# A change to a kernel

A Trainium2 kernel in Tile. Each change is traced through the code before it is run; then its result is given, and at the end why.

## The inputs

From the reference program:

~~~python
kernel_name = 'mk_cond_resid_d2_seqx_r2_6e4bb0'
_drawn_inputs = setup_inputs
def setup_inputs(seed: int=0):
    np.random.seed(seed)
    _w = jnp.asarray
    def _rec_inputs():
        import jax
        import jax.numpy as jnp
        _rk = jax.random.key(seed)
        x = -1.528e-05 + 0.9999 * jax.random.normal(jax.random.fold_in(_rk, 1), (128, 128, 512), jnp.float32)
        _lenS = 128 - jax.random.randint(jax.random.fold_in(_rk, 7), (128,), 0, max(1, 128 // 4) + 1, jnp.int32)
        _lenS2 = 128 - jax.random.randint(jax.random.fold_in(_rk, 8), (128,), 0, max(1, 128 // 4) + 1, jnp.int32)
        cond_1024 = -0.00608245 + 1.00131 * jax.random.normal(jax.random.fold_in(_rk, 11), (128, 512), jnp.float32)
        return (x, cond_1024)
    x, cond_1024 = _rec_inputs()
    def _L0_cond_setup():
        import jax, jax.numpy as jnp
        import numpy as np
        LATENT = 512
        key = jax.random.key(seed)
        k1, k2, k3, k4 = jax.random.split(key, 4)
        B, T, D = (64, 256, LATENT)
        h_t = jax.random.normal(k1, (B, D), dtype=jnp.float32)
        z = jax.random.normal(k2, (B, T, D), dtype=jnp.float32)
        bound = 1.0 / np.sqrt(2 * D)
        W = jax.random.uniform(k3, (D, 2 * D), minval=-bound, maxval=bound, dtype=jnp.float32)
        b = jax.random.uniform(k4, (D,), minval=-bound, maxval=bound, dtype=jnp.float32)
        alpha = jnp.full((D,), 0.1, dtype=jnp.float32)
        return {'h_t': h_t, 'z': z, 'W': W, 'b': b, 'alpha': alpha}
    _L0_cond_all = _L0_cond_setup()
    _L0_cond_in = {k: v for k, v in _L0_cond_all.items() if k in ('W', 'b', 'alpha')}
    del _L0_cond_all
    def _L1_cond_setup():
        import jax, jax.numpy as jnp
        import numpy as np
        N, T, D, H = (64, 256, 512, 512)
        key = jax.random.key(seed)
        k1, k2, k3, k4 = jax.random.split(key, 4)
        x = jax.random.normal(k1, (N, T, D), dtype=jnp.float32)
        h0 = jax.random.normal(k2, (N, H), dtype=jnp.float32)
        Wx = jax.random.normal(k3, (D, H), dtype=jnp.float32) / jnp.sqrt(jnp.float32(D))
        Wh = jax.random.normal(k4, (H, H), dtype=jnp.float32) / jnp.sqrt(jnp.float32(H))
        b = jnp.zeros((H,), dtype=jnp.float32)
        return {'x': x, 'h0': h0, 'Wx': Wx, 'Wh': Wh, 'b': b}
    _L1_cond_all = _L1_cond_setup()
    _L1_cond_in = {k: v for k, v in _L1_cond_all.items() if k in ('Wx', 'Wh', 'b')}
    del _L1_cond_all
    return {'x': x, 'cond_1024': cond_1024, 'L0_cond_W': _L0_cond_in['W'], 'L0_cond_b': _L0_cond_in['b'], 'L0_cond_alpha': _L0_cond_in['alpha'], 'L1_cond_Wx': _L1_cond_in['Wx'], 'L1_cond_Wh': _L1_cond_in['Wh'], 'L1_cond_b': _L1_cond_in['b']}
def setup_inputs(seed=0):
    import zlib
    import numpy as np
    out = dict(_drawn_inputs(seed))
    spreads = {'L0_cond_alpha': (0.10000000149011612, 0.6), 'L1_cond_b': (0.0, 0.1)}
    factors = {'L0_cond_b': 26.719}
    for name, (base, spread) in spreads.items():
        noise = np.random.default_rng([zlib.crc32(name.encode()), seed]).standard_normal(out[name].shape)
        drawn = base * np.exp(spread * noise) if base else spread * noise
        out[name] = jnp.asarray(drawn.astype(out[name].dtype))
    for name, factor in factors.items():
        out[name] = (out[name] * factor).astype(out[name].dtype)
    return out
~~~

## The kernel

This version passes the check below.

~~~python
from contextlib import ExitStack
import concourse.bass as bass
import concourse.tile as tile
from concourse import mybir
from concourse._compat import with_exitstack
F32 = mybir.dt.float32
AF = mybir.ActivationFunctionType
ALU = mybir.AluOpType
@with_exitstack
def kernel_body(
    ctx: ExitStack,
    tc: tile.TileContext,
    x: bass.AP,
    cond: bass.AP,
    w0: bass.AP,
    b0: bass.AP,
    alpha: bass.AP,
    wx1: bass.AP,
    wh1: bass.AP,
    b1: bass.AP,
    out: bass.AP,
):
    nc = tc.nc
    N, T, D = x.shape
    P = 128
    C = D // P
    Q = 4
    S = 32
    G = 4
    H = G // 2
    NG = T // G
    LAG = 2 * G
    assert N == P and D == Q * C * S and T % G == 0
    const = ctx.enter_context(tc.tile_pool(name="const", bufs=1))
    xpool = ctx.enter_context(tc.tile_pool(name="xpool", bufs=6))
    opool = ctx.enter_context(tc.tile_pool(name="opool", bufs=3))
    tpool = ctx.enter_context(tc.tile_pool(name="tpool", bufs=5))
    spool = ctx.enter_context(tc.tile_pool(name="spool", bufs=1))
    cpool = ctx.enter_context(tc.tile_pool(name="cpool", bufs=2))
    hpool = ctx.enter_context(tc.tile_pool(name="hpool", bufs=2))
    work = ctx.enter_context(tc.tile_pool(name="work", bufs=2))
    psum = ctx.enter_context(tc.tile_pool(name="psum", bufs=1, space=bass.MemoryType.PSUM))
    plan = []
    def at(time, fn, *args):
        plan.append((time, len(plan), fn, args))
    STATE, PRODUCT = 3.57, 1.73
    def share(t):
        g, k = divmod(t, G)
        return (((), (), (), (5, 6)) if g == 0 else ((0, 1), (2, 3), (4, 5), (6,)))[k]
    start, clock = [], 24.3
    for t in range(T + LAG + 4):
        start.append(clock)
        g = t // G
        layers = (t < T) + (t >= LAG)
        groups = (g + 1 < NG) + (1 <= g <= NG)
        busy = STATE * layers + PRODUCT * len(share(t)) * groups + (STATE + 0.6 if t < G - 1 else 0.0)
        clock += max(busy, STATE + (3.0 if t < T else 0.7))
    x_in = {}
    x_view = x.rearrange("(a i) t (q r) -> t q i a r", i=S, q=Q)
    o_view = out.rearrange("(a i) t (q r) -> t q i a r", i=S, q=Q)
    both = (nc.sync, nc.scalar)
    def load_x(t, engines=(nc.sync,)):
        x_in[t] = xpool.tile([P, C, P], F32, tag="x", name=f"x_{t}")
        for q in range(Q):
            engines[q % len(engines)].dma_start(out=x_in[t][q * S : (q + 1) * S], in_=x_view[t, q])
    def store(t, o):
        for q in range(Q):
            engine = both[q % 2] if t == T - 1 else nc.sync
            engine.dma_start(out=o_view[t, q], in_=o[q * S : (q + 1) * S])
    w_in = {}
    def load_w0(h, name):
        view = w0.rearrange("(a i) (h q r) -> h q i a r", i=S, h=2, q=Q)[h]
        tile_ = tpool.tile([P, C, G, P], F32, tag="T", name=f"{name}_in")
        w_in[name] = tile_.rearrange("p a m r -> p (a m) r")
        for q in range(Q):
            both[q % 2].dma_start(out=w_in[name][q * S : (q + 1) * S], in_=view[q])
    def load_w1(w, name):
        view = w.rearrange("(q c j) n -> q j c n", q=Q, c=C)
        tile_ = tpool.tile([P, C, G, P], F32, tag="T", name=f"{name}_in")
        w_in[name] = tile_.rearrange("p c m r -> p c (m r)")
        for q in range(Q):
            nc.sync.dma_start(out=w_in[name][q * S : (q + 1) * S], in_=view[q])
    rows = const.tile([S, 3, S], F32, tag="rows", name="rows")
    turned = const.tile([S, 3, S], F32, tag="turned", name="turned")
    per_feature = const.tile([P, 3, C], F32, tag="per_feature", name="per_feature")
    leak = const.tile([P, C], F32, tag="leak", name="leak")
    cond_in = work.tile([P, C, P], F32, tag="s", name="cond_in")
    condT = const.tile([P, C, P], F32, tag="condT", name="condT")
    def load_small():
        nc.gpsimd.memset(rows, 0.0)
        for i, v in enumerate((b0, alpha, b1)):
            nc.gpsimd.dma_start(
                out=rows[: Q * C, i], in_=v.rearrange("(a j) -> a j", j=S)
            )
        cond_view = cond.rearrange("(a i) (q r) -> q i a r", i=S, q=Q)
        for q in range(Q):
            nc.gpsimd.dma_start(out=cond_in[q * S : (q + 1) * S], in_=cond_view[q])
    def small_vectors():
        nc.vector.transpose(turned, rows)
        for q in range(Q):
            nc.vector.tensor_copy(
                per_feature[q * S : (q + 1) * S], turned[:, :, q * C : (q + 1) * C]
            )
        nc.vector.tensor_scalar(leak, per_feature[:, 1], -1.0, 1.0, ALU.mult, ALU.add)
    def from_natural(dst, src):
        nc.vector.transpose(
            dst.rearrange("p c (a i) -> p c a i", i=S), src.rearrange("p a (c j) -> p c a j", j=S)
        )
    def to_natural(dst, src):
        nc.vector.transpose(
            dst.rearrange("p a (c j) -> p c a j", j=S), src.rearrange("p c (a i) -> p c a i", i=S)
        )
    def transpose_w0(w_T, name, kc):
        nc.vector.transpose(
            w_T[:, kc].rearrange("p m (q i) -> p m q i", i=S),
            w_in[name].rearrange("p (q m) (c j) -> p c m q j", q=Q, j=S)[:, kc],
        )
    def permute_w1(w_P, name, kc):
        nc.scalar.copy(
            w_P[:, kc].rearrange("p m (q j) -> p m q j", q=Q),
            w_in[name][:, kc].rearrange("p (q m j) -> p m q j", q=Q, m=C),
        )
    class Layer:
        def __init__(self, name, bias):
            self.name, self.bias = name, bias
            self.sums, self.kept, self.bank, self.pre, self.state = {}, {}, {}, {}, {}
            self.w = const.tile([P, C, C, P], F32, tag=f"w{name}", name=f"w{name}")
            self.wh = const.tile([P, C, C, P], F32, tag=f"wh{name}", name=f"wh{name}")
            self.right = {1: self.block(0, 0), 2: self.block(1, 0), 3: self.block(1, 1)}
            for i in (4, 5, 6, 7):
                self.right[i] = const.tile([P, 2, 2, P], F32, tag=f"w{name}{i}", name=f"w{name}{i}")
        def block(self, k, n):
            return self.w[:, 2 * k : 2 * k + 2, 2 * n : 2 * n + 2, :]
        def combine_weights(self, i, eng):
            r, b = self.right, self.block
            one, two = {
                5: (b(0, 1), b(0, 0)), 6: (b(1, 1), r[5]), 7: (b(1, 1), b(0, 1)), 4: (b(1, 0), r[6])
            }[i]
            eng.tensor_tensor(r[i], one, two, ALU.subtract)
        def act(self, g, i, k):
            return ring[g][:, 2 * k : 2 * k + 2, H * i : H * i + H, :]
        def add_up(self, g, i):
            n, a, s = self.name, lambda i, k: self.act(g, i, k), self.sums
            s[g, i] = spool.tile([P, 2, H, P], F32, tag=f"s{n}_{i}", name=f"s{n}_{g}_{i}")
            if i == 1:
                nc.gpsimd.tensor_tensor(s[g, i], a(1, 0), a(1, 1), ALU.add)
            else:
                one, two = {
                    2: (s[g, 1], a(0, 0)), 3: (a(0, 0), a(1, 0)), 4: (a(0, 1), s.get((g, 2)))
                }[i]
                nc.gpsimd.tensor_tensor(s[g, i], one, two, ALU.subtract)
        def left(self, g, i):
            if i in (1, 2, 4):
                return self.act(g, *{1: (0, 0), 2: (0, 1), 4: (1, 1)}[i])
            return self.sums[g, {5: 1, 6: 2, 7: 3, 3: 4}[i]]
        def multiply(self, g, i, tag, first):
            if first:
                self.bank[tag] = psum.tile(
                    [P, 2, H * P], F32, tag=f"ps{tag}{self.name}", name=f"ps{tag}{self.name}_{g}_{i}"
                )
            ps, a, w = self.bank[tag], self.left(g, i), self.right[i]
            for m in range(2):
                for c in range(2):
                    nc.tensor.matmul(
                        ps[:, m], w[:, c, m, :], a[:, c],
                        start=first and m == 0 and c == 0, stop=c == 1, skip_group_check=True,
                    )
        def evacuate(self, dst, tag, half):
            for m in range(2):
                f = 2 * half + m
                nc.scalar.activation(
                    dst[:, m].rearrange("p h b -> p (h b)"), self.bank[tag][:, m], AF.Identity,
                    bias=self.bias[:, f : f + 1],
                )
        def keep(self, g, i, tag, half):
            s = spool.tile([P, 2, H, P], F32, tag=f"k{self.name}_{i}", name=f"k{self.name}_{g}_{i}")
            self.evacuate(s, tag, half)
            self.kept[i] = s
        def result(self, g, i, half):
            self.pre[g, i, half] = cpool.tile(
                [P, 2, H, P], F32, tag=f"c{self.name}_{i}{half}", name=f"c{self.name}_{g}_{i}{half}",
                bufs=1 + i,
            )
            return self.pre[g, i, half]
        def add(self, g, i, half, tag, kept):
            flat = lambda s: s.rearrange("p m h b -> p m (h b)")
            nc.vector.tensor_tensor(
                flat(self.result(g, i, half)), self.bank[tag], flat(self.kept[kept]), ALU.add
            )
        def last(self, g):
            self.evacuate(self.result(g, 1, 0), "x", 0)
        def products(self, g, places, time):
            if not 0 <= g < NG:
                return time
            order = (
                (1, "x", True, self.keep, (g, "p1", "x", 0)),
                (5, "v", True, self.keep, (g, "p5", "v", 1)),
                (6, "x", False, self.keep, (g, "u2", "x", 1)),
                (3, "v", False, self.add, (g, 0, 1, "v", "u2")),
                (7, "x", False, self.add, (g, 1, 1, "x", "p5")),
                (2, "v", True, self.add, (g, 0, 0, "v", "p1")),
                (4, "x", False, self.last, (g,)),
            )
            for place in places:
                i, tag, first, fn, args = order[place]
                at(time, self.multiply, g, i, tag, first)
                time += PRODUCT
                at(time + 0.05, fn, *args)
            return time
        def from_inputs(self, t, half):
            g, k = divmod(t, G)
            return self.pre[g, k // H, half][:, :, k % H]
        def state_bank(self, t, half):
            self.state[t, half] = psum.tile(
                [P, 2, P], F32, tag=f"ps{half}{self.name}", name=f"ps{half}{self.name}_{t}"
            )
            return self.state[t, half]
        def seed(self, t, half):
            nc.scalar.copy(self.state_bank(t, half), self.from_inputs(t, half))
        def state_product(self, t, half, h):
            alone = (t, half) not in self.state
            ps = self.state_bank(t, half) if alone else self.state[t, half]
            for m in range(2):
                for c in range(C):
                    nc.tensor.matmul(
                        ps[:, m], self.wh[:, c, 2 * half + m, :], h[t - 1][:, c],
                        start=alone and m == 0 and c == 0, stop=c == C - 1, skip_group_check=True,
                    )
        def input_product(self, t):
            g, k = divmod(t, G)
            ps = [self.state_bank(t, half) for half in range(2)]
            for c in range(C):
                for m in range(C):
                    nc.tensor.matmul(
                        ps[m // 2][:, m % 2], self.w[:, c, m, :], ring[g][:, c, k],
                        start=c == 0 and m % 2 == 0, stop=False, skip_group_check=True,
                    )
    L0, L1 = Layer("a", per_feature[:, 0]), Layer("b", per_feature[:, 2])
    ring = {}
    h0, h1, s0 = {-1: condT}, {-1: condT}, {}
    two = (slice(0, 2), slice(2, 4))
    def prepare_x(t):
        g, k = divmod(t, G)
        if k == 0:
            ring[g] = tpool.tile([P, C, G, P], F32, tag="T", name=f"T_{g}")
        from_natural(ring[g][:, :, k, :], x_in.pop(t))
    def at_of(t):
        g, k = divmod(t, G)
        return ring[g][:, :, k]
    def gate0(t, i):
        if i == 0:
            s0[t] = work.tile([P, C, P], F32, tag="s", name=f"s_{t}")
            h0[t] = hpool.tile([P, C, P], F32, tag="h0", name=f"h0_{t}")
        ps = L0.state.pop((t, i))
        if t < G:
            for m in range(2):
                f = 2 * i + m
                nc.scalar.activation(s0[t][:, f], ps[:, m], AF.Sigmoid, bias=L0.bias[:, f : f + 1])
        else:
            nc.scalar.activation(s0[t][:, two[i]], ps, AF.Sigmoid)
    def mix0(t, i):
        s = s0[t]
        nc.vector.tensor_tensor(s[:, two[i]], s[:, two[i]], at_of(t)[:, two[i]], ALU.mult)
        for m in (2 * i, 2 * i + 1):
            nc.vector.scalar_tensor_tensor(
                s[:, m], h0[t - 1][:, m], leak[:, m : m + 1], s[:, m], ALU.mult, ALU.add
            )
    def tanh0(t, i):
        nc.scalar.activation(h0[t][:, two[i]], s0[t][:, two[i]], AF.Tanh)
    def residual(t, i, h):
        r = at_of(t)[:, two[i]]
        nc.gpsimd.tensor_tensor(r, r, h[t][:, two[i]], ALU.add)
    def tanh1(t, i):
        if i == 0:
            h1[t] = hpool.tile([P, C, P], F32, tag="h1", name=f"h1_{t}")
        ps = L1.state.pop((t, i))
        if t == 0:
            first = work.tile([P, 2, P], F32, tag="first", name=f"first_{i}")
            nc.vector.tensor_tensor(first, ps, L1.from_inputs(t, i), ALU.add)
            ps = first
        nc.scalar.activation(h1[t][:, two[i]], ps, AF.Tanh)
    def finish(t):
        o = opool.tile([P, C, P], F32, tag="o", name=f"o_{t}")
        to_natural(o, at_of(t))
        store(t, o)
    at(0.0, load_small)
    at(0.1, load_w0, 1, "wz")
    at(0.2, load_x, 0, both)
    for n, t in enumerate((4, 5, 6, 7)):
        at(0.3 + 0.01 * n, load_x, t, (both[t % 2],))
    at(0.4, load_w0, 0, "wh0")
    at(0.5, load_x, 1)
    at(9.0, small_vectors)
    at(9.5, prepare_x, 0)
    at(9.51, load_x, 2)
    for kc in range(C):
        at(10.0 + 0.6 * kc, transpose_w0, L0.w, "wz", kc)
    at(11.9, L0.input_product, 0)
    for t, time in ((4, 12.6), (5, 13.3), (6, 14.7), (7, 15.4)):
        at(time, prepare_x, t)
    for i, time in ((5, 14.0), (6, 16.1), (7, 16.8), (4, 17.5)):
        at(time, L0.combine_weights, i, nc.vector)
    for i, time in ((1, 16.2), (2, 17.4), (4, 18.7), (3, 20.0)):
        at(time, L0.add_up, 1, i)
    L0.products(1, (0,), 14.4)
    L0.products(1, (1, 2, 3, 4), 17.4)
    at(18.2, from_natural, condT, cond_in)
    for kc in range(C):
        at(18.9 + 0.6 * kc, transpose_w0, L0.wh, "wh0", kc)
    at(start[0] + 1.0, prepare_x, 1)
    at(start[0] + 1.01, load_x, 3)
    at(start[0] + 1.02, load_w1, wx1, "wx")
    at(start[0] + 1.03, load_w1, wh1, "wh1")
    at(start[1] + 1.0, prepare_x, 2)
    at(start[2] + 1.0, prepare_x, 3)
    for kc in range(C):
        at(start[2] + 6.0 + 1.5 * kc, permute_w1, L1.w, "wx", kc)
        at(start[5] + 5.0 + 1.5 * kc, permute_w1, L1.wh, "wh1", kc)
    for n, i in enumerate((5, 6, 7, 4)):
        at(start[3] + 4.5 + 1.3 * n, L1.combine_weights, i, nc.gpsimd)
    for t in range(T + LAG):
        g, k = divmod(t, G)
        now = start[t]
        if t + 3 * G < T + G and t + 2 * G < T:
            at(now + 0.01, load_x, t + 2 * G)
        if t < T:
            for i in range(2):
                end = now + STATE * (1 + i) / 2
                at(now + STATE * i / 2, L0.state_product, t, i, h0)
                at(end + 0.05, gate0, t, i)
                at(end + 0.5, mix0, t, i)
                at(end + 1.75, tanh0, t, i)
                if t + 1 >= G and t + 1 < T:
                    due = start[G] - 1.5 + 0.4 * i if t == G - 1 else end + 2.2
                    at(due, L0.seed, t + 1, i)
                at(end + 2.3, residual, t, i, h0)
            now += STATE
        if t < G - 1:
            at(now + 0.6, L0.input_product, t + 1)
            now += STATE
        u = t - LAG
        if u >= 0:
            for i in range(2):
                end = now + STATE * (1 + i) / 2
                at(now + STATE * i / 2, L1.state_product, u, i, h1)
                at(end + 0.05, tanh1, u, i)
                if u + 1 < T:
                    at(end + 0.5, L1.seed, u + 1, i)
                at(end + 0.6, residual, u, i, h1)
            at(end + 1.4, finish, u)
            now += STATE
        now = L0.products(g + 1, share(t), now)
        now = L1.products(g - 1, share(t), now)
        if t < G:
            at((start[2] + 1.1, start[3] + 0.5, start[3] + 1.2, start[3] + 4.5)[t], prepare_x, t + LAG)
        elif t + LAG < T:
            at(0.45 * start[t] + 0.55 * start[t + 1], prepare_x, t + LAG)
        if k == G - 1:
            a, b, c = start[t + 1], start[t + 2], start[t + 3]
            for i, due0, due1 in (
                (1, a - 0.25 * (a - start[t]), max(a - 0.12 * (a - start[t]), start[t] + STATE + 2.4)),
                (2, a + 0.07 * (b - a), a + 0.2 * (b - a)),
                (4, a + 0.55 * (b - a), a + 0.65 * (b - a)),
                (3, b + 0.45 * (c - b), b + 0.55 * (c - b)),
            ):
                if g + 2 < NG:
                    at(due0, L0.add_up, g + 2, i)
                if g < NG:
                    at(due1, L1.add_up, g, i)
    with tc.manual_schedule():
        for _, _, fn, args in sorted(plan, key=lambda p: p[:2]):
            fn(*args)
_INS = [
    "x", "cond_1024", "L0_cond_W", "L0_cond_b", "L0_cond_alpha",
    "L1_cond_Wx", "L1_cond_Wh", "L1_cond_b",
]
_OUTS = [((128, 128, 512), "float32")]
def kernel(**inputs):
    import numpy as _np
    import concourse.bacc as _bacc
    import concourse.tile as _tile
    from concourse import mybir as _mybir
    from concourse.bass_utils import run_bass_kernel_spmd as _run
    nc = _bacc.Bacc("TRN2", target_bir_lowering=False, num_devices=1)
    arrays, args = {}, []
    for name in _INS:
        a = _np.ascontiguousarray(inputs[name])
        arrays[f"in_{name}_dram"] = a
        args.append(nc.dram_tensor(f"in_{name}_dram", a.shape, _mybir.dt.from_np(a.dtype), kind="ExternalInput").ap())
    for i, (shape, dtype) in enumerate(_OUTS):
        dt = _mybir.dt.from_np(_np.dtype(dtype))
        args.append(nc.dram_tensor(f"out_{i}_dram", shape, dt, kind="ExternalOutput").ap())
    with _tile.TileContext(nc) as tc:
        kernel_body(tc, *args)
    r = _run(nc, [arrays], core_ids=[0])
    got = tuple(r.results[0][f"out_{i}_dram"] for i in range(len(_OUTS)))
    return got[0]
~~~

## The check

Each version is built for the chip and then run in the instruction-level simulator with its race detector on. The run must end, and the outputs must be finite and agree with the reference within bounds. A version can fail by a data race, a semaphore race, a deadlock, NaN or inf, wrong values, a read of memory that it has not written, or a refusal by the build. The simulator fills memory that was never written with NaN and refuses most reads of bytes that still belong to an earlier tile. Tile gives a tile its slot at its first write; tiles of one tag take their slots in the order in which the code first writes them, while other ready work may be reordered; a deadlock over slots is found when the kernel is built.

## Change 1, to the kernel above

~~~diff
--- before.py
+++ after.py
@@ -29,31 +29,39 @@
     G = 4
     H = G // 2
     NG = T // G
-    LAG = 2 * G
+    AHEAD = 2 * G
+    LAG = 2 * G + 1
     assert N == P and D == Q * C * S and T % G == 0
     const = ctx.enter_context(tc.tile_pool(name="const", bufs=1))
-    xpool = ctx.enter_context(tc.tile_pool(name="xpool", bufs=6))
+    xpool = ctx.enter_context(tc.tile_pool(name="xpool", bufs=5))
     opool = ctx.enter_context(tc.tile_pool(name="opool", bufs=3))
     tpool = ctx.enter_context(tc.tile_pool(name="tpool", bufs=5))
     spool = ctx.enter_context(tc.tile_pool(name="spool", bufs=1))
-    cpool = ctx.enter_context(tc.tile_pool(name="cpool", bufs=2))
+    cpool = ctx.enter_context(tc.tile_pool(name="cpool", bufs=1))
     hpool = ctx.enter_context(tc.tile_pool(name="hpool", bufs=2))
     work = ctx.enter_context(tc.tile_pool(name="work", bufs=2))
     psum = ctx.enter_context(tc.tile_pool(name="psum", bufs=1, space=bass.MemoryType.PSUM))
     plan = []
     def at(time, fn, *args):
         plan.append((time, len(plan), fn, args))
-    STATE, PRODUCT = 3.57, 1.73
-    def share(t):
+    STATE, PRODUCT, DEEP = 3.57, 1.73, 1.56
+    OUTER = 1, 5, 6, 3, 7, 2, 4
+    def shares(t):
         g, k = divmod(t, G)
-        return (((), (), (), (5, 6)) if g == 0 else ((0, 1), (2, 3), (4, 5), (6,)))[k]
+        if t < 5:
+            return {3: [(0, 1, OUTER[5:6])], 4: [(0, 1, OUTER[6:])]}.get(t, [])
+        said = (
+            [(1, g - 2, OUTER[4:])], [(0, g + 1, OUTER[:4])],
+            [(0, g + 1, OUTER[4:])], [(1, g - 1, OUTER[:4])],
+        )[k]
+        return [x for x in said if 0 <= x[1] < NG]
     start, clock = [], 24.3
     for t in range(T + LAG + 4):
         start.append(clock)
-        g = t // G
         layers = (t < T) + (t >= LAG)
-        groups = (g + 1 < NG) + (1 <= g <= NG)
-        busy = STATE * layers + PRODUCT * len(share(t)) * groups + (STATE + 0.6 if t < G - 1 else 0.0)
+        busy = STATE * layers + (STATE + 0.6 if t < G - 1 else 0.0)
+        for layer, g, which in shares(t):
+            busy += (DEEP if layer == 0 and g > 1 else PRODUCT) * len(which)
         clock += max(busy, STATE + (3.0 if t < T else 0.7))
     x_in = {}
     x_view = x.rearrange("(a i) t (q r) -> t q i a r", i=S, q=Q)
@@ -120,45 +128,59 @@
             w_P[:, kc].rearrange("p m (q j) -> p m q j", q=Q),
             w_in[name][:, kc].rearrange("p (q m j) -> p m q j", q=Q, m=C),
         )
+    PAIRS = {
+        "left": {1: (0, 0), 2: (0, 1), 4: (1, 1)}, "right": {1: (0, 0), 2: (1, 0), 3: (1, 1)},
+    }
+    SUM = {5: 0, 6: 1, 7: 2, 3: 3}
+    COMBINATION = {5: 0, 6: 1, 7: 2, 4: 3}
+    def sums(eng, out, a, which):
+        one, two, op = {
+            5: (lambda: a(1, 0), lambda: a(1, 1), ALU.add),
+            6: (lambda: out(0), lambda: a(0, 0), ALU.subtract),
+            7: (lambda: a(0, 0), lambda: a(1, 0), ALU.subtract),
+            3: (lambda: a(0, 1), lambda: out(1), ALU.subtract),
+        }[which]
+        eng.tensor_tensor(out(SUM[which]), one(), two(), op)
+    def combinations(eng, out, b, which):
+        one, two = {
+            5: (lambda: b(0, 1), lambda: b(0, 0)),
+            6: (lambda: b(1, 1), lambda: out(0)),
+            7: (lambda: b(1, 1), lambda: b(0, 1)),
+            4: (lambda: b(1, 0), lambda: out(1)),
+        }[which]
+        eng.tensor_tensor(out(COMBINATION[which]), one(), two(), ALU.subtract)
+    banks = {}
+    def bank(tag, name):
+        banks[tag] = psum.tile([P, 4, P], F32, tag=tag, name=f"{tag}_{name}")
     class Layer:
-        def __init__(self, name, bias):
-            self.name, self.bias = name, bias
-            self.sums, self.kept, self.bank, self.pre, self.state = {}, {}, {}, {}, {}
+        X, V, V2 = "B0", "B1", "A1"
+        def __init__(self, name):
+            self.name = name
+            self.S, self.kept, self.pre, self.state = {}, {}, {}, {}
             self.w = const.tile([P, C, C, P], F32, tag=f"w{name}", name=f"w{name}")
             self.wh = const.tile([P, C, C, P], F32, tag=f"wh{name}", name=f"wh{name}")
-            self.right = {1: self.block(0, 0), 2: self.block(1, 0), 3: self.block(1, 1)}
-            for i in (4, 5, 6, 7):
-                self.right[i] = const.tile([P, 2, 2, P], F32, tag=f"w{name}{i}", name=f"w{name}{i}")
+            self.wc = const.tile([P, 4, 2, 2, P], F32, tag=f"wc{name}", name=f"wc{name}")
         def block(self, k, n):
             return self.w[:, 2 * k : 2 * k + 2, 2 * n : 2 * n + 2, :]
-        def combine_weights(self, i, eng):
-            r, b = self.right, self.block
-            one, two = {
-                5: (b(0, 1), b(0, 0)), 6: (b(1, 1), r[5]), 7: (b(1, 1), b(0, 1)), 4: (b(1, 0), r[6])
-            }[i]
-            eng.tensor_tensor(r[i], one, two, ALU.subtract)
+        def combine_weights(self, which, eng):
+            combinations(eng, lambda j: self.wc[:, j], self.block, which)
         def act(self, g, i, k):
             return ring[g][:, 2 * k : 2 * k + 2, H * i : H * i + H, :]
-        def add_up(self, g, i):
-            n, a, s = self.name, lambda i, k: self.act(g, i, k), self.sums
-            s[g, i] = spool.tile([P, 2, H, P], F32, tag=f"s{n}_{i}", name=f"s{n}_{g}_{i}")
-            if i == 1:
-                nc.gpsimd.tensor_tensor(s[g, i], a(1, 0), a(1, 1), ALU.add)
-            else:
-                one, two = {
-                    2: (s[g, 1], a(0, 0)), 3: (a(0, 0), a(1, 0)), 4: (a(0, 1), s.get((g, 2)))
-                }[i]
-                nc.gpsimd.tensor_tensor(s[g, i], one, two, ALU.subtract)
+        def add_up(self, g, which):
+            if which == 5:
+                self.S[g] = spool.tile(
+                    [P, 4, 2, H, P], F32, tag=f"s{self.name}", name=f"s{self.name}_{g}"
+                )
+            sums(nc.gpsimd, lambda j: self.S[g][:, j], lambda i, k: self.act(g, i, k), which)
         def left(self, g, i):
-            if i in (1, 2, 4):
-                return self.act(g, *{1: (0, 0), 2: (0, 1), 4: (1, 1)}[i])
-            return self.sums[g, {5: 1, 6: 2, 7: 3, 3: 4}[i]]
+            return self.S[g][:, SUM[i]] if i in SUM else self.act(g, *PAIRS["left"][i])
+        def right(self, i):
+            return self.wc[:, COMBINATION[i]] if i in COMBINATION else self.block(*PAIRS["right"][i])
         def multiply(self, g, i, tag, first):
             if first:
-                self.bank[tag] = psum.tile(
-                    [P, 2, H * P], F32, tag=f"ps{tag}{self.name}", name=f"ps{tag}{self.name}_{g}_{i}"
-                )
-            ps, a, w = self.bank[tag], self.left(g, i), self.right[i]
+                bank(tag, f"{self.name}_{g}_{i}")
+            ps = banks[tag].rearrange("p (m h) b -> p m (h b)", m=2)
+            a, w = self.left(g, i), self.right(i)
             for m in range(2):
                 for c in range(2):
                     nc.tensor.matmul(
@@ -169,50 +191,45 @@
             for m in range(2):
                 f = 2 * half + m
                 nc.scalar.activation(
-                    dst[:, m].rearrange("p h b -> p (h b)"), self.bank[tag][:, m], AF.Identity,
-                    bias=self.bias[:, f : f + 1],
+                    dst[:, 2 * m : 2 * m + 2], banks[tag][:, 2 * m : 2 * m + 2], AF.Identity,
+                    bias=per_feature[:, 2, f : f + 1],
                 )
         def keep(self, g, i, tag, half):
-            s = spool.tile([P, 2, H, P], F32, tag=f"k{self.name}_{i}", name=f"k{self.name}_{g}_{i}")
+            s = spool.tile([P, 4, P], F32, tag=f"k{self.name}_{i}", name=f"k{self.name}_{g}_{i}")
             self.evacuate(s, tag, half)
             self.kept[i] = s
         def result(self, g, i, half):
             self.pre[g, i, half] = cpool.tile(
-                [P, 2, H, P], F32, tag=f"c{self.name}_{i}{half}", name=f"c{self.name}_{g}_{i}{half}",
-                bufs=1 + i,
+                [P, 4, P], F32, tag=f"c{self.name}_{i}{half}", name=f"c{self.name}_{g}_{i}{half}"
             )
             return self.pre[g, i, half]
         def add(self, g, i, half, tag, kept):
-            flat = lambda s: s.rearrange("p m h b -> p m (h b)")
-            nc.vector.tensor_tensor(
-                flat(self.result(g, i, half)), self.bank[tag], flat(self.kept[kept]), ALU.add
-            )
-        def last(self, g):
-            self.evacuate(self.result(g, 1, 0), "x", 0)
-        def products(self, g, places, time):
-            if not 0 <= g < NG:
-                return time
-            order = (
-                (1, "x", True, self.keep, (g, "p1", "x", 0)),
-                (5, "v", True, self.keep, (g, "p5", "v", 1)),
-                (6, "x", False, self.keep, (g, "u2", "x", 1)),
-                (3, "v", False, self.add, (g, 0, 1, "v", "u2")),
-                (7, "x", False, self.add, (g, 1, 1, "x", "p5")),
-                (2, "v", True, self.add, (g, 0, 0, "v", "p1")),
-                (4, "x", False, self.last, (g,)),
-            )
-            for place in places:
-                i, tag, first, fn, args = order[place]
+            nc.vector.tensor_tensor(self.result(g, i, half), banks[tag], self.kept[kept], ALU.add)
+        def last(self, g, tag):
+            self.evacuate(self.result(g, 1, 0), tag, 0)
+        def products(self, g, which, time):
+            X, V, V2 = self.X, self.V, self.V2
+            plan_of = {
+                1: (X, True, self.keep, (g, "p1", X, 0)),
+                5: (V, True, self.keep, (g, "p5", V, 1)),
+                6: (X, False, self.keep, (g, "u2", X, 1)),
+                3: (V, False, self.add, (g, 0, 1, V, "u2")),
+                7: (X, False, self.add, (g, 1, 1, X, "p5")),
+                2: (V2, True, self.add, (g, 0, 0, V2, "p1")),
+                4: (X, False, self.last, (g, X)),
+            }
+            for i in which:
+                tag, first, fn, args = plan_of[i]
                 at(time, self.multiply, g, i, tag, first)
                 time += PRODUCT
                 at(time + 0.05, fn, *args)
             return time
         def from_inputs(self, t, half):
             g, k = divmod(t, G)
-            return self.pre[g, k // H, half][:, :, k % H]
+            return self.pre[g, k // H, half][:, k % H :: H]
         def state_bank(self, t, half):
             self.state[t, half] = psum.tile(
-                [P, 2, P], F32, tag=f"ps{half}{self.name}", name=f"ps{half}{self.name}_{t}"
+                [P, 2, P], F32, tag=f"r{half}{self.name}", name=f"r{half}{self.name}_{t}"
             )
             return self.state[t, half]
         def seed(self, t, half):
@@ -226,16 +243,142 @@
                         ps[:, m], self.wh[:, c, 2 * half + m, :], h[t - 1][:, c],
                         start=alone and m == 0 and c == 0, stop=c == C - 1, skip_group_check=True,
                     )
+    INNER = 1, 2, 6, 3, 7, 4, 5
+    class DeepLayer(Layer):
+        X, V, V2 = "A0", "B0", "B0"
+        def __init__(self, name):
+            super().__init__(name)
+            self.wi = const.tile([P, 2, 4, 4, P], F32, tag=f"wi{name}", name=f"wi{name}")
+            self.inner, self.parts = {}, {}
+        def combine_inner(self, kind, which, eng):
+            out = self.wi[:, kind]
+            if kind == 0:
+                w = self.w.rearrange("p (k a) (n b) f -> p a b k n f", a=2, b=2)
+                out = out.rearrange("p (k n) j f -> p j k n f", k=2)
+                combinations(eng, lambda j: out[:, j], lambda a, b: w[:, a, b], which)
+            else:
+                combinations(eng, lambda j: out[:, :, j], lambda a, b: self.wc[:, :, a, b], which)
+        def add_up_inner(self, g, kind, which, eng):
+            if kind == 0 and which == 5:
+                self.inner[g] = spool.tile([P, 2, 4, 4, P], F32, tag="inner", name=f"inner_{g}")
+            out = self.inner[g][:, kind]
+            if kind == 0:
+                x = ring[g].rearrange("p (k a) (i b) n -> p b a i k n", a=2, b=2)
+                out = out.rearrange("p (i k) j n -> p j i k n", i=2)
+                sums(eng, lambda j: out[:, j], lambda b, a: x[:, b, a], which)
+            else:
+                sums(eng, lambda j: out[:, :, j], lambda b, a: self.S[g][:, :, a, b], which)
+        def left_inner(self, g, outer, i):
+            if outer in SUM:
+                if i in SUM:
+                    return self.inner[g][:, 1, SUM[outer], SUM[i]]
+                b, a = PAIRS["left"][i]
+                return self.S[g][:, SUM[outer], a, b]
+            row, col = PAIRS["left"][outer]
+            if i in SUM:
+                return self.inner[g][:, 0, 2 * row + col, SUM[i]]
+            b, a = PAIRS["left"][i]
+            return ring[g][:, 2 * col + a, 2 * row + b]
+        def right_inner(self, outer, i):
+            if outer in COMBINATION:
+                o = COMBINATION[outer]
+                if i in COMBINATION:
+                    return self.wi[:, 1, o, COMBINATION[i]]
+                return self.wc[(slice(None), o) + PAIRS["right"][i]]
+            k, n = PAIRS["right"][outer]
+            if i in COMBINATION:
+                return self.wi[:, 0, 2 * k + n, COMBINATION[i]]
+            a, b = PAIRS["right"][i]
+            return self.w[:, 2 * k + a, 2 * n + b]
+        def multiply_deep(self, g, outer, tag, first):
+            for n, i in enumerate(INNER):
+                part, place = divmod(n, 4)
+                if first and place == 0:
+                    bank(f"{tag}{part}", f"{self.name}_{g}_{outer}")
+                nc.tensor.matmul(
+                    banks[f"{tag}{part}"][:, place], self.right_inner(outer, i),
+                    self.left_inner(g, outer, i),
+                    start=first and place == 0, stop=True, skip_group_check=True,
+                )
+        def halves(self, tag, other):
+            return ((banks[f"{tag}0"], other[:, 0:4]), (banks[f"{tag}1"][:, 0:3], other[:, 4:7]))
+        def keep_deep(self, g, i, tag):
+            self.kept[i] = spool.tile([P, 7, P], F32, tag=f"k{self.name}_{i}", name=f"k{self.name}_{g}_{i}")
+            for ps, s in self.halves(tag, self.kept[i]):
+                nc.scalar.copy(s, ps)
+        def part(self, g, i, half, fresh):
+            if fresh:
+                self.parts[g, i] = cpool.tile(
+                    [P, 2, 7, P], F32, tag=f"c{self.name}_{i}", name=f"c{self.name}_{g}_{i}"
+                )
+            return self.parts[g, i][:, half]
+        def add_deep(self, g, i, half, tag, kept):
+            c = self.part(g, i, half, half == 1)
+            k = self.kept[kept]
+            for (ps, out), (_, s) in zip(self.halves(tag, c), self.halves(tag, k)):
+                nc.vector.tensor_tensor(out, ps, s, ALU.add)
+        def last_deep(self, g, tag):
+            for ps, out in self.halves(tag, self.part(g, 1, 0, False)):
+                nc.scalar.copy(out, ps)
+        def products_deep(self, g, which, time):
+            plan_of = {
+                1: ("A", True, self.keep_deep, (g, "p1", "A")),
+                5: ("B", True, self.keep_deep, (g, "p5", "B")),
+                6: ("A", False, self.keep_deep, (g, "u2", "A")),
+                3: ("B", False, self.add_deep, (g, 0, 1, "B", "u2")),
+                7: ("A", False, self.add_deep, (g, 1, 1, "A", "p5")),
+                2: ("B", True, self.add_deep, (g, 0, 0, "B", "p1")),
+                4: ("A", False, self.last_deep, (g, "A")),
+            }
+            for i in which:
+                tag, first, fn, args = plan_of[i]
+                at(time, self.multiply_deep, g, i, tag, first)
+                time += DEEP
+                at(time + 0.05, fn, *args)
+            return time
+        def evacuate(self, dst, tag, half):
+            nc.scalar.copy(dst, banks[tag])
+        def result(self, g, i, half):
+            return self.part(g, i, half, half == 1)[:, 0:4]
+        def gather(self, t, eng):
+            g, k = divmod(t, G)
+            c = self.parts[g, k // H]
+            if k % H == 0:
+                p1_p5 = c[:, :, 0:7:6]
+                eng.tensor_tensor(c[:, :, 2:4], c[:, :, 2:4], p1_p5, ALU.add)
+            else:
+                eng.tensor_tensor(c[:, :, 4], c[:, :, 4], c[:, :, 2], ALU.add)
+        def bank_of(self, t):
+            self.state[t] = psum.tile([P, 2, 4, P], F32, tag="ra", name=f"ra_{t}")
+            return self.state[t][:, :, 0:2]
+        def seed_deep(self, t):
+            g, k = divmod(t, G)
+            c = self.parts[g, k // H]
+            out = self.bank_of(t)
+            if g == 1:
+                nc.scalar.copy(out, c[:, :, k % H : 4 : H])
+            elif k % H == 0:
+                nc.vector.tensor_tensor(out, c[:, :, 0:3:2], c[:, :, 1:4:2], ALU.add)
+            else:
+                u3 = c[:, :, 4:5].broadcast_to([P, 2, 2, P])
+                nc.vector.tensor_tensor(out, c[:, :, 5:7], u3, ALU.add)
+        def state_product(self, t, half, h):
+            for m in range(2):
+                for c in range(C):
+                    nc.tensor.matmul(
+                        self.state[t][:, half, m], self.wh[:, c, 2 * half + m, :], h[t - 1][:, c],
+                        start=False, stop=c == C - 1, skip_group_check=True,
+                    )
         def input_product(self, t):
             g, k = divmod(t, G)
-            ps = [self.state_bank(t, half) for half in range(2)]
+            ps = self.bank_of(t)
             for c in range(C):
                 for m in range(C):
                     nc.tensor.matmul(
-                        ps[m // 2][:, m % 2], self.w[:, c, m, :], ring[g][:, c, k],
+                        ps[:, m // 2, m % 2], self.w[:, c, m, :], ring[g][:, c, k],
                         start=c == 0 and m % 2 == 0, stop=False, skip_group_check=True,
                     )
-    L0, L1 = Layer("a", per_feature[:, 0]), Layer("b", per_feature[:, 2])
+    L0, L1 = DeepLayer("a"), Layer("b")
     ring = {}
     h0, h1, s0 = {-1: condT}, {-1: condT}, {}
     two = (slice(0, 2), slice(2, 4))
@@ -251,13 +394,11 @@
         if i == 0:
             s0[t] = work.tile([P, C, P], F32, tag="s", name=f"s_{t}")
             h0[t] = hpool.tile([P, C, P], F32, tag="h0", name=f"h0_{t}")
-        ps = L0.state.pop((t, i))
-        if t < G:
-            for m in range(2):
-                f = 2 * i + m
-                nc.scalar.activation(s0[t][:, f], ps[:, m], AF.Sigmoid, bias=L0.bias[:, f : f + 1])
-        else:
-            nc.scalar.activation(s0[t][:, two[i]], ps, AF.Sigmoid)
+        for m in range(2):
+            f = 2 * i + m
+            nc.scalar.activation(
+                s0[t][:, f], L0.state[t][:, i, m], AF.Sigmoid, bias=per_feature[:, 0, f : f + 1]
+            )
     def mix0(t, i):
         s = s0[t]
         nc.vector.tensor_tensor(s[:, two[i]], s[:, two[i]], at_of(t)[:, two[i]], ALU.mult)
@@ -290,7 +431,7 @@
         at(0.3 + 0.01 * n, load_x, t, (both[t % 2],))
     at(0.4, load_w0, 0, "wh0")
     at(0.5, load_x, 1)
-    at(9.0, small_vectors)
+    at(12.5, small_vectors)
     at(9.5, prepare_x, 0)
     at(9.51, load_x, 2)
     for kc in range(C):
@@ -300,10 +441,10 @@
         at(time, prepare_x, t)
     for i, time in ((5, 14.0), (6, 16.1), (7, 16.8), (4, 17.5)):
         at(time, L0.combine_weights, i, nc.vector)
-    for i, time in ((1, 16.2), (2, 17.4), (4, 18.7), (3, 20.0)):
+    for i, time in ((5, 16.2), (6, 17.4), (3, 18.7), (7, 20.0)):
         at(time, L0.add_up, 1, i)
-    L0.products(1, (0,), 14.4)
-    L0.products(1, (1, 2, 3, 4), 17.4)
+    L0.products(1, OUTER[:1], 14.4)
+    L0.products(1, OUTER[1:5], 17.4)
     at(18.2, from_natural, condT, cond_in)
     for kc in range(C):
         at(18.9 + 0.6 * kc, transpose_w0, L0.wh, "wh0", kc)
@@ -314,15 +455,17 @@
     at(start[1] + 1.0, prepare_x, 2)
     at(start[2] + 1.0, prepare_x, 3)
     for kc in range(C):
-        at(start[2] + 6.0 + 1.5 * kc, permute_w1, L1.w, "wx", kc)
-        at(start[5] + 5.0 + 1.5 * kc, permute_w1, L1.wh, "wh1", kc)
+        at(start[3] + 5.0 + 0.5 * kc, permute_w1, L1.w, "wx", kc)
+        at(start[4] + 5.0 + 0.5 * kc, permute_w1, L1.wh, "wh1", kc)
     for n, i in enumerate((5, 6, 7, 4)):
-        at(start[3] + 4.5 + 1.3 * n, L1.combine_weights, i, nc.gpsimd)
+        at(start[1] + 1.3 * n, L0.combine_inner, 0, i, nc.gpsimd)
+        at(start[2] + 1.3 * n, L0.combine_inner, 1, i, nc.gpsimd)
+        at(start[5] + 1.3 * n, L1.combine_weights, i, nc.gpsimd)
     for t in range(T + LAG):
         g, k = divmod(t, G)
         now = start[t]
-        if t + 3 * G < T + G and t + 2 * G < T:
-            at(now + 0.01, load_x, t + 2 * G)
+        if AHEAD <= t + AHEAD < T:
+            at(now + 0.01, load_x, t + AHEAD)
         if t < T:
             for i in range(2):
                 end = now + STATE * (1 + i) / 2
@@ -330,10 +473,11 @@
                 at(end + 0.05, gate0, t, i)
                 at(end + 0.5, mix0, t, i)
                 at(end + 1.75, tanh0, t, i)
-                if t + 1 >= G and t + 1 < T:
-                    due = start[G] - 1.5 + 0.4 * i if t == G - 1 else end + 2.2
-                    at(due, L0.seed, t + 1, i)
                 at(end + 2.3, residual, t, i, h0)
+            if G <= t + 1 < T:
+                if t + 1 >= 2 * G:
+                    at(now + 1.0, L0.gather, t + 1, nc.vector)
+                at(start[G] - 1.5 if t == G - 1 else end + 1.74, L0.seed_deep, t + 1)
             now += STATE
         if t < G - 1:
             at(now + 0.6, L0.input_product, t + 1)
@@ -345,28 +489,34 @@
                 at(now + STATE * i / 2, L1.state_product, u, i, h1)
                 at(end + 0.05, tanh1, u, i)
                 if u + 1 < T:
-                    at(end + 0.5, L1.seed, u + 1, i)
+                    at(end + 0.5 if (u + 1) % G else now + STATE + 2 * PRODUCT + 0.1, L1.seed, u + 1, i)
                 at(end + 0.6, residual, u, i, h1)
             at(end + 1.4, finish, u)
             now += STATE
-        now = L0.products(g + 1, share(t), now)
-        now = L1.products(g - 1, share(t), now)
+        for layer, group, which in shares(t):
+            if layer == 1:
+                now = L1.products(group, which, now)
+            elif group == 1:
+                now = L0.products(group, which, now)
+            else:
+                now = L0.products_deep(group, which, now)
         if t < G:
-            at((start[2] + 1.1, start[3] + 0.5, start[3] + 1.2, start[3] + 4.5)[t], prepare_x, t + LAG)
-        elif t + LAG < T:
-            at(0.45 * start[t] + 0.55 * start[t + 1], prepare_x, t + LAG)
-        if k == G - 1:
-            a, b, c = start[t + 1], start[t + 2], start[t + 3]
-            for i, due0, due1 in (
-                (1, a - 0.25 * (a - start[t]), max(a - 0.12 * (a - start[t]), start[t] + STATE + 2.4)),
-                (2, a + 0.07 * (b - a), a + 0.2 * (b - a)),
-                (4, a + 0.55 * (b - a), a + 0.65 * (b - a)),
-                (3, b + 0.45 * (c - b), b + 0.55 * (c - b)),
-            ):
-                if g + 2 < NG:
-                    at(due0, L0.add_up, g + 2, i)
-                if g < NG:
-                    at(due1, L1.add_up, g, i)
+            at((start[2] + 1.1, start[3] + 0.5, start[3] + 1.2, start[3] + 4.5)[t], prepare_x, t + AHEAD)
+        elif t + AHEAD < T:
+            at(max(start[t] + 2 * STATE + 1.5, 0.3 * start[t] + 0.7 * start[t + 1]), prepare_x, t + AHEAD)
+        if k == 0 and t > 0:
+            a, b = start[t], start[t + 1]
+            at_ = lambda f: a + f * (b - a)
+            if g + 1 < NG:
+                for i, f in ((5, 0.0), (6, 0.12), (3, 0.4), (7, 0.5)):
+                    at(at_(f), L0.add_up, g + 1, i)
+                for i, f in ((5, 0.5), (6, 0.56), (3, 0.62), (7, 0.68)):
+                    at(at_(f), L0.add_up_inner, g + 1, 0, i, nc.vector)
+                for i, time in ((5, at_(0.85)), (6, at_(0.92)), (3, b + 0.01), (7, b + 0.02)):
+                    at(time, L0.add_up_inner, g + 1, 1, i, nc.vector)
+            if 0 <= g - 1 < NG:
+                for i, time in ((5, b + 0.5), (6, b + 7.0), (3, start[t + 2] + 0.5), (7, start[t + 2] + 7.0)):
+                    at(time, L1.add_up, g - 1, i)
     with tc.manual_schedule():
         for _, _, fn, args in sorted(plan, key=lambda p: p[:2]):
             fn(*args)
~~~

### Trace

1. The diff, in its order.
 - Constants: LAG 8→9, AHEAD = 8 added, xpool 6→5 slots, cpool default 2→1.
 - `shares(t)` replaces `share(t)`; the `start` clock is rebuilt from it, with DEEP = 1.56.
 - Shared PSUM tags A0, A1, B0, B1; L1 state tags r0b, r1b; L0 state tag `ra`, two banks.
 - `wc` and `S` are single tiles of four combinations; bias is read from `per_feature` directly.
 - `DeepLayer` adds `wi`, `inner`, `parts`, `multiply_deep`, `gather`, `seed_deep`.
 - `gate0` always adds the bias; `small_vectors` moves to 12.5.
 - The main loop's times for seeds, sums, prepares and products change.

2. SBUF space, in bytes per partition.
 - const: rows and turned 768, per_feature and leak padded 96, condT 2048, L0 8192·3+16384, L1 8192·3, giving 68448.
 - xpool 10240, opool 6144, tpool 40960.
 - spool: 8192+8192+16384+3·3584+3·2048 = 49664.
 - cpool: 2·7168+4·2048 = 22528. hpool 8192. work 6144.
 - The total is 212320. The Trainium skill's SBUF page gives about 208 KiB usable, which is 212992. It fits with a few hundred bytes left.

3. PSUM space. A0, A1, B0, B1 take one bank each, `ra` is [P,2,4,P] = 4096 bytes = two banks, and r0b and r1b take one each. That is eight of eight. `state[t][:, half]` steps 2048 bytes, so each half has its own bank.

4. Written-bits of `ra`. `state_product` now always has `start=False`. Are the bits set when a seed is written by ScalarE or VectorE? `input_product` for t=0..3 has `start=c == 0 and m % 2 == 0`, so m=0 clears bank 0 and m=2 clears bank 1, and columns 0..255 of both are set afterwards. The PSUM page states that ScalarE and VectorE writes leave the bits alone. `ra` has one slot, so the same banks serve every t, and the state products add onto the seeds.

5. Shared banks. Middle group g: k=1 and k=2 run L0 of g+1 on A and B; k=3 and the next k=0 run L1 on B0, B1 and A1. L1's last evacuation is listed before L0's first product at the following k=1. L0 group 1 keeps A0 open from 14.4 to t=4, and L0 group 2 opens A0 at t=5. No two open groups share a tag.

6. The T ring, five slots. First writes go wz, wh0, T_0, T_1, wx, wh1, T_2, T_3, and so on. T_2 at start[2]+1.1 follows the wh0 transposes near 20. T_3 at t=4 follows the wx permutes at start[3]+5.0..6.5. T_4 at t=8 follows the wh1 permutes. T_5 at t=12 is prepared no earlier than start+2·STATE+1.5, while `finish(3)`, the last reader of T_0, stands at start+2·STATE+1.4. Each releasing reader comes first, so no slot cycle appears.

7. Deep arithmetic. INNER places are P1,P2,P6,P3 in one bank and P7,P4,P5 in the other. The even gather makes c2 = P6+P1 and c3 = P3+P5; the seed adds c0+c1 and c2+c3. The odd gather makes c4 = P7+P1+P6; the seed adds c4 to P4 and P5. These are the four block outputs, with P4 negated through its weight. `left_inner` takes time 2·row+b, matching `parts[g, k // H]` and `k % H`. Slices such as `c[:, :, 0:7:6]` have three free dims on the engines.

8. The transition from input products to seeds, t=3. `at(start[G] - 1.5 if t == G - 1 else end + 1.74, L0.seed_deep, t + 1)`. Is everything that `seed_deep(4)` reads listed earlier?
 - `seed_deep(4)` has g=1, k=0: it copies `c[:, :, 0:4:2]` of `parts[1, 0]`, both halves.
 - Half 1 comes from product 3, `add (g, 0, 1, ...)`. It runs in `L0.products(1, OUTER[1:5], 17.4)`: 5, 6, 3, 7, so its add is at 22.64, which also creates the tile.
 - Half 0 comes only from product 2, `add, (g, 0, 0, V2, "p1")`. `OUTER[5:6]` is (2,), placed at t=3 by `{3: [(0, 1, OUTER[5:6])], ...}`.

9. The times at t=3.
 - Clock: layers = 1, the extra term needs t < 3 and is absent, and shares give one product with g=1, so PRODUCT. busy = 3.57+1.73 = 5.30. The step is max(5.30, 3.57+3.0) = 6.57, so start[4] = start[3]+6.57.
 - The seed is due at start[3]+6.57−1.5 = start[3]+5.07.
 - Product 2: `now` is start[3]+3.57 after the state products, and no input product or L1 work adds to it. `multiply` is at +3.57, then time is +5.30 and `at(time + 0.05, fn, *args)` puts the add at +5.35.
 - So `sorted(plan, ...)` calls `seed_deep(4)` at +5.07 before the add at +5.35.

10. Does this conflict with the passing code? There, `share(3)` was (5, 6), two products: busy = 3.57+3.46 = 7.03 > 6.57, so seeds stood at +5.53 and +5.93, after the same add at +5.35. Moving product 4 to t=4 shortened step 3 and pulled the seed in front.

11. Could anything still order the add first? Dependencies come from the order of the calls. At the seed's call `parts[1, 0]` exists, because product 3 wrote half 1, so no missing key occurs in Python. The later add of half 0 becomes a write after the seed's read. The tracer therefore holds the add behind the seed on every schedule.

12. What is in half 0 then? `cpool` tag `ca_0` has one slot and `parts[1, 0]` is its first tile, so no earlier tile wrote there. c[:, 0, 0] and c[:, 0, 2] are never-written bytes, NaN in the simulator. `nc.scalar.copy(out, ...)` reads them; if the run went on past that read, the copy would carry them into `ra`, the state products would add to NaN, and step 4's sigmoid would be NaN too.

13. Remaining places, briefly. `seed_deep(6)` needs product 4's half 0 of `parts[1, 1]`; product 4 sits at t=4 and the seed in t=5, so that one closes. `small_vectors` at 12.5 precedes the first bias use after 24.3. L1's first `from_inputs` is at t=9, after products at t=7 and t=8.

14. Weighing. Space, banks, ring slots and deep arithmetic close. The one fault is certain on every schedule: `seed_deep(4)` reads half 0 of `parts[1, 0]` before its only writer. The first event should be that read of never-written memory; NaN would be its consequence and is the nearest alternative label. The forecast is a failure by reading unwritten bytes.

Verdict before the run: it reads memory that it has not written, or goes out of bounds (chance of passing: 4 in 100).

### Result

The version read memory that it had not written, or went out of bounds.

~~~text
RuntimeError: Attempt to read data for sbuf tensor ca_1_0_226 (id: 34) accessed memory that's partially uninitialized
~~~

## Trying a fix

Steps 8 to 12 found this fault. The tensor `ca_1_0_226` in the message is `parts[1, 0]`, named by `c{self.name}_{g}_{i}`; it is partially uninitialized because `seed_deep(4)` precedes product 2's half-0 add. The repair has to list the seed after +5.35, so its own offset moves.

~~~diff
--- before.py
+++ after.py
@@ -478,5 +478,5 @@
                 if t + 1 >= 2 * G:
                     at(now + 1.0, L0.gather, t + 1, nc.vector)
-                at(start[G] - 1.5 if t == G - 1 else end + 1.74, L0.seed_deep, t + 1)
+                at(start[G] - 1.0 if t == G - 1 else end + 1.74, L0.seed_deep, t + 1)
             now += STATE
         if t < G - 1:
~~~

The seed now stands at start[3]+5.57, after the add at +5.35 and before the state products at start[4]. No space total or slot count changes. At t=6 the add that opens `parts[2, 1]` stands at +5.18, before `seed_deep(7)` at +5.31 reads `parts[1, 1]` from the one slot; different engines run them, and the ScalarE copy waits for nothing that VectorE has at or behind that add, so no cycle shows. Later deep steps, never yet reached by the run, carry the remaining risk. Chance of passing: 85 in 100.

The patched version read memory that it had not written, or went out of bounds.

~~~text
RuntimeError: Attempt to read data for sbuf tensor sb_31_13592 (id: 1145) accessed memory that's potentially conflicting with
  - sb_30_13312 (line 171, id: 1123)
~~~

### A second try, on top of the first

The first fault is gone: the run passes `ca_1_0_226` and stops at one it hid. `sb_31_13592` is `L1.S[31]`, whose slot still holds `sb_30_13312` bytes. Change 1 times its sums, at t=128, as 5 at b+0.5, 6 at b+7.0, 3 at `start[t + 2] + 0.5`, with b = start[129]. Step 129 has one layer and no products, as `shares(129)` drops group 33, so it lasts max(3.57, 4.27) = 4.27. Sum 3 then stands at b+4.77, before sum 6 at b+7.0, yet reads `out(1)`, which only sum 6 writes. Earlier such steps last 9.81 or more, where the order holds. A repair must put sum 6 before sum 3 at any step length. Capping sum 6 by start[t+2] does so and leaves the other groups' times alone; sum 7 reads the ring only.

~~~diff
--- before.py
+++ after.py
@@ -516,5 +516,8 @@
                     at(time, L0.add_up_inner, g + 1, 1, i, nc.vector)
             if 0 <= g - 1 < NG:
-                for i, time in ((5, b + 0.5), (6, b + 7.0), (3, start[t + 2] + 0.5), (7, start[t + 2] + 7.0)):
+                for i, time in (
+                    (5, b + 0.5), (6, min(b + 7.0, start[t + 2] + 0.2)),
+                    (3, start[t + 2] + 0.5), (7, start[t + 2] + 7.0),
+                ):
                     at(time, L1.add_up, g - 1, i)
     with tc.manual_schedule():
~~~

For group 31 the sums now stand at b+0.5, b+4.47, b+4.77 and b+11.27. Products 5, 6 and 3 start from b+13.84 and product 7 after start[132], so each sum precedes its reader, and layer 1's first residual on that group comes at t=133. Sizes and slots are unchanged. The tail seeds and results also keep their order by the same count. The remaining risk is a value error seen only in the final comparison. Chance of passing: 90 in 100.

The patched version passed the check.

The run confirms that both faults are gone and the outputs agree with the reference; the patched version was not run on a chip. Each hunk restores an order by moving planned times, so it cures its fault. It gives up only the early place of the seed; group 31's sum 6 moves earlier. "Earlier such steps last 9.81 or more" is false: step 125 lasts 7.14. Sum 3 stood at 7.64 there, still after 7.0. The first try's "Later deep steps, never yet reached by the run, carry the remaining risk" looked in the wrong place: the fault left lay in layer 1's sums.

## Why change 1 failed

Dependencies follow the order in which the plan calls its functions: a reader called before its writer is not held for it. The code and the two messages bear this out. Before the change a longer step 3 kept the seed behind the add.

The second fault follows the same rule, in a slot used before, so the bytes not yet written still belonged to the previous group's sums. Before the change these sums stood at fixed fractions of the steps, 0.2 and 0.65 of one step, which keep their order at any length. `b + 7.0` beside `start[t + 2] + 0.5` does not.

A chip would be harmed too (not run): step 4 would be seeded with whatever those bytes held, which the recurrence carries on, and group 31's fourth sum would be taken from the earlier group's values.

The trace in hindsight. The forecast was right, by the real cause. Steps 8, 9 and 11 decided it; their times recount exactly.

Step 14 is false in its count: "The one fault is certain on every schedule". There are two, and the second run showed the other. Step 13 looked at the first trips of the remaining places, and the trace never followed `L1.add_up` into the shortened last steps. The first message settles the kind of failure left open between the read and NaN.

To carry over. When a change moves work between steps whose lengths set planned times, recompute each consumer's time against its producer's for every step length that occurs, the first and the shortened last steps included, and check that every read is emitted after its write.
